# A change to a kernel

A Trainium2 kernel in raw Bass. Each change is traced through the code before it is run; then its result is given, and at the end why.

## The inputs

From the reference program:

~~~python
kernel_name = 'mk_metaformer_d1_conv_nhwc128_2ec4f1'
~~~

The reference program's inputs, by name, type and shape:

~~~text
x: float32 [4, 32, 128, 128]
L0_conv_key_w: float32 [1, 16, 16, 9, 2]
L0_conv_key_skip_w: float32 [1, 16]
L0_conv_key_skip_b: float32 [16]
L0_conv_query_w: float32 [1, 16, 16, 9, 2]
L0_conv_query_skip_w: float32 [1, 16]
L0_conv_query_skip_b: float32 [16]
L0_conv_value_w: float32 [1, 16, 16, 9, 2]
L0_conv_value_skip_w: float32 [1, 16]
L0_conv_value_skip_b: float32 [16]
L0_conv_proj_w: float32 [16, 1, 32, 17, 2]
L0_conv_proj_skip_w: float32 [16, 1]
L0_conv_proj_skip_b: float32 [1]
L0_conv_norm1_g: float32 [1]
L0_conv_norm1_b: float32 [1]
L0_conv_attn_norm_g: float32 [1]
L0_conv_attn_norm_b: float32 [1]
L0_conv_norm2_g: float32 [1]
L0_conv_norm2_b: float32 [1]
L0_conv_mixer_w1: float32 [1, 1, 32, 17, 2]
L0_conv_mixer_skip_w1: float32 [1, 1]
L0_conv_mixer_skip_b1: float32 [1]
L0_conv_mixer_norm_g1: float32 [1]
L0_conv_mixer_norm_b1: float32 [1]
L0_conv_mixer_w2: float32 [1, 1, 32, 17, 2]
L0_conv_mixer_skip_w2: float32 [1, 1]
L0_conv_mixer_skip_b2: float32 [1]
L0_conv_mixer_norm_g2: float32 [1]
L0_conv_mixer_norm_b2: float32 [1]
L0_conv_mixer_out_g: float32 [1]
L0_conv_mixer_out_b: float32 [1]
L0_ffn_W: float32 [128, 128]
L0_ffn_V: float32 [128, 128]
L0_ffn_gamma: float32 [128]
L0_ffn_beta: float32 [128]
~~~

## The kernel

This version passes the check below. Parts that the changes do not touch are left out, as marked.

~~~python
from contextlib import ExitStack
import numpy as np
import concourse.bass as bass
from concourse import mybir
F32 = mybir.dt.float32
I32 = mybir.dt.int32
ALU = mybir.AluOpType
ACT = mybir.ActivationFunctionType
AX = mybir.AxisListType
NT, H, W = 128, 128, 128
NB, TB = 4, 32
NH, HG = 16, 4
MH, MW = 32, 16
MODES = MW * 2 * MH
LH, LW = 16, 8
NF = 65
PIX = H * W
# ... lines 18 to 31 stand in the diff
GUESS = 0.5
Q = H // STEPS
CHUNKS = TB * Q
# ... lines 35 to 41 stand in the diff
ROW_AT = {n: (i, 1) for i, n in enumerate(SCALARS)}
for _i, _n in enumerate(["query_skip_w", "key_skip_w", "value_skip_w", "proj_skip_w"]):
    ROW_AT[_n] = (len(SCALARS) + NH * _i, NH)
# ... lines 45 to 48 left out
def constants():
    n = np.arange(128)
    def func(f, k):
# ... lines 52 to 58 stand in the diff
        edge[:, 0, i] = func(f, k) * half[i]
        edge[:, 1, i] = {"c": 1, "s": -1}[f] * func("s" if f == "c" else "c", k) * half[i]
# ... lines 61 to 64 left out
    modes = np.zeros((2, 64, 2, 2, 16))
    for w in range(1, 17):
        c, sn = FUNCS.index(("c", w)), FUNCS.index(("s", w))
        modes[0, c, :, 0, w - 1] = 1
        modes[0, sn, :, 1, w - 1] = -1
# ... lines 70 to 79 stand in the diff
    basis17 = np.concatenate([cw, sw[:, 1:]], 1) / 128
    fr = np.zeros((128, 128))
    fr[:64] = np.concatenate([ch.T, -sh.T], 0)
    block = np.zeros((128, 512))
    for j in range(4):
        block[32 * j:32 * j + 16, 128 * j:128 * j + 128] = 2 * cw.T[1:17]
# ... lines 86 to 92 stand in the diff
        x += p.shape[1]
    return np.concatenate(out, 1).astype(np.float32), at
CONST, CONST_AT = constants()
def metaformer(nc, t, out):
# ... lines 97 to 100 left out
    with ctx:
# ... lines 102 to 105 left out
        PS = ctx.enter_context(nc.psum_tensor("PS", [128, 8, 512], F32))
        CST = sb("CST", [128, CONST.shape[1]])
        def const(name):
# ... lines 109 to 120 stand in the diff
        BIG3 = sb("BIG3", [128, PIX])
        SML = sb("SML", [128, 2624])
        FLAG = sb("FLAG", [1, 1], I32)
        def flat(a):
            n = 1
            for k in a.shape:
                n *= k
            names = "abcde"[:len(a.shape)]
            v = a.rearrange(" ".join(names) + " -> (" + " ".join(names) + ")") if len(names) > 1 else a
            return v.unsqueeze(0)
# ... lines 131 to 143 stand in the diff
        w_key = wcp[:, 1376:1664].rearrange("n (h w v) -> n h w v", h=LH, v=2)
        w_qry = wcp[:, 1664:1952].rearrange("n (h w v) -> n h w v", h=LH, v=2)
        wy = BIG3[0:NH, 10276:11812].rearrange("n (w k h) -> n w k h", k=3, h=MH)
# ... lines 147 to 150 left out
        qk_c = SML[0:NH, 0:512].rearrange("n (k w h) -> n k w h", k=4, h=LH)
        mqt = BIG3[:, 11940:11956]
        mqn = BIG3[:, 11956:11972]
        xlow = SML[:, 0:256].rearrange("t (v w h) -> t v w h", v=2, w=LW)
# ... lines 155 to 160 stand in the diff
        gf = BIG3[:, 12416:12544]
# ... lines 162 to 166 left out
        g_s = BIG3[:, 1536:1664]
        cbd = BIG3[:, 1664:1792]
        cf = BIG3[:, 1792:1920]
# ... lines 170 to 173 left out
        ssum = BIG3[:, 2128:2144]
# ... lines 175 to 182 stand in the diff
        x_mix = BIG3[:, 5632:5632 + 512 * MIX_RING].rearrange("t (k w h) -> t k w h", k=MIX_RING, h=H)
        zt = BIG3[0:64, 0:4096].rearrange("k (t p) -> k t p", p=32)
        ta1 = BIG3[:, 4096:8192].rearrange("k (g n) -> k g n", n=H)
        y_m = BIG3[:, 8192:9216]
        ma = BIG3[:, 9216:10240]
# ... lines 188 to 202 left out
        ts = BIG3[:, 10336:11872].rearrange("t (w k h) -> t w k h", k=3, h=MH)
# ... lines 204 to 206 left out
        cft = SML[:, 1024:1152]
        acft = SML[:, 1152:1280]
        ln_r = SML[:, 1024:1152]
        ln_b = SML[:, 1152:1280]
        w_t = SML[:, 1280:1408]
        v_t = SML[:, 1408:1536]
# ... lines 213 to 220 left out
        ln_tmp = SML[:, 2496:2624].rearrange("p (k v) -> p k v", v=16)
        bn_st = SML[:, 1984:2176].rearrange("p (g c) -> p g c", c=6)
        scn = {}
        def s(name):
            if name not in scn:
                scn[name] = len(scn)
                assert len(scn) <= 54
            return sc[:, scn[name]:scn[name] + 1]
        def prm(name):
            a, n = ROW_AT[name]
            return PRM[:, a:a + n]
        def modes(a):
# ... lines 233 to 235 left out
        wy_rows = nc.dram_tensor("wy_rows", [NH, 3 * MW * MH], F32).ap()
        xn_tok = nc.dram_tensor("xn_rows", [NT, H, W], F32).ap()
        xn_row = xn_tok.rearrange("t h w -> h t w")
        sems = {}
        def S(name):
            if name not in sems:
                sems[name] = sem(name)
            return sems[name]
        def bank(k):
            return PS[:, k, :]
        cx_ps = PS[:, 0:2, :].rearrange("t a n -> t (a n)")
# ... lines 247 to 253 stand in the diff
            u, j = n // 2, n % 2
# ... lines 255 to 272 left out
                    move(e, n).then_inc(S(name + ("_act" if act else "_dve")), 1)
# ... lines 274 to 282 stand in the diff
            yield slice(31, 16, -1), v[:, 1, :, :, 1:16]
            yield slice(16, 17), v[:, 1, :, :, 0:1]
# ... lines 285 to 332 left out
        def _(sp):
            n = CONST_AT["edge"][0]
            sp.dma_start(CST[:, 0:n], t["const"][:, 0:n]).then_inc(S("basis_in"), 16)
            for c in range(XC):
# ... lines 337 to 379 stand in the diff
            for g in range(G4):
                if g >= 3:
                    sp.wait_ge(S("xa"), g - 2)
                sp.dma_start(stage[:, g % 3, :, :],
                             x_row[:, 4 * g:4 * g + 4, :]).then_inc(S(f"stage_in{g % 3}"), 16)
            for g in range(G4):
                sp.wait_ge(S("result"), g + 1)
# ... lines 387 to 393 stand in the diff
            def link(ins):
# ... lines 395 to 414 stand in the diff
            def a(part, k):
                return w_val[:, 8 * k:8 * k + 8, 1:9, part].rearrange("n h w -> n w h")
            for part in range(2):
                link(pool.tensor_scalar(wy[:, :, 1 + part, :], b(part), wv, None, ALU.mult))
            for k, lo in enumerate(lows):
# ... lines 420 to 425 left out
                for part in range(2):
                    o = wy[:, 0:LW, 1 + part, lo]
                    link(pool.tensor_scalar(tk, a(part, k), ps, None, ALU.mult))
                    pool.tensor_tensor(o, o, tk, ALU.add).then_inc(S("wy"), 1)
                    pool.wait_ge(S("wy"), 2 * k + part + 1)
            wy_re, wy_im = wy[:, :, 1, :], wy[:, :, 2, :]
# ... lines 432 to 438 stand in the diff
                    if g >= MIX_RING:
# ... lines 440 to 474 left out
        def _(pe):
            def mm(o, l, rhs, start=True, stop=True, **k):
                return pe.matmul(o, l, rhs, start=start, stop=stop, **k)
            def tr(o, i):
# ... lines 479 to 525 stand in the diff
            mm(PS[:, 4, 0:32], rx[0:64, 0, :], modes0_fn[0:64, :])
            mm(PS[:, 4, 32:64], rx[:, 16, :], modes_fn[:, 32:64])
            for k in range(1, 16):
                last = mm(PS[:, 4 + k // 8, 64 * (k % 8):64 * (k % 8) + 64], rx[:, k, :], modes_fn)
            last.then_inc(S("modes_filled"), 1)
# ... lines 531 to 544 stand in the diff
            pe.wait_ge(S("u_dve"), 3)
            pe.wait_ge(S("u_act"), 1)
            for n, (part, u) in enumerate(((0, u_rr), (1, u_ri), (1, u_ir), (0, u_ii))):
                for b in range(NB):
                    tb = slice(TB * b, TB * b + TB)
# ... lines 550 to 559 stand in the diff
                            rhs = v[:, :, 0::2, :] if a else v[:, :, 1:2, :].to_broadcast([128, 8, 2, MH])
# ... lines 561 to 591 stand in the diff
                if n % 4 == 0:
                    pe.wait_ge(S(f"z3_{i}"), n // 4 + 1)
                for p in range(4 * n, 4 * n + 4):
                    part, w = p // 16, p % 16
# ... lines 596 to 606 left out
            for g in range(32):
# ... lines 608 to 616 left out
                if g == 3:
                    pe.wait_ge(S("kap_dg"), 1)
                    mm(PS[:, 3, 0:128], ones, dg).then_inc(S("kap_filled"), 1)
# ... lines 620 to 686 left out
            for i in range(G4 + LAG_W):
# ... lines 688 to 702 left out
                if g >= 0:
# ... lines 704 to 706 left out
                    mm(bank(2 + g % 2), w_t, ln_w[:, g % 2]).then_inc(S("wx_filled"), 1)
            pe.wait_ge(S("bn"), G4)
            mm(PS[:, 7, 511:512], v_t, ones[:, 0:1]).then_inc(S("v_sum_filled"), 1)
            def sweep(n, k0, j0, turns):
                for dj in range(0 if j0 == 0 else 1, 2):
                    for g in range(GR):
                        if dj:
                            pe.wait_ge(S("state"), GR * k0 + g + 1)
                        else:
                            pe.wait_ge(S("start"), n * GR + (g + 1))
                        mm(sums(g, dj), v_t, at(y_s, g, j0) if dj else start(g)).then_inc(S("vy"), 1)
                def turn(i):
                    for dj in range(2):
                        for g in range(GR):
                            pe.wait_ge(S("state"), i * (2 * GR) + (GR * (k0 + dj) + g + 1 - GR))
                            mm(sums(g, dj), v_t, at(y_s, g, i * 2 + (j0 + dj - 1))).then_inc(S("vy"), 1)
                turns((STEPS - j0) // 2, turn)
            def judge(p):
                pe.wait_ge(S("gap"), 1)
                tr(PS[0:1, 0, 0:128], s("gap")).then_inc(S("gap_filled"), 1)
# ... lines 727 to 735 left out
        def _(act):
# ... lines 737 to 739 left out
            def root(o, i):
                roots[0] += 1
# ... lines 742 to 769 stand in the diff
            act.wait_ge(S("modes_filled"), 1)
            for part in range(2):
                for h, v in mode_parts():
                    last = act.activation(ts[:, :, 2 - 2 * part, h], v[:, :, part], ACT.Copy, scale=s("s1"))
                last.then_inc(S("ts"), 1)
# ... lines 775 to 778 left out
            act.wait_ge(S("rx_filled"), 8)
# ... lines 780 to 783 left out
            act.wait_ge(S("s_shift"), 1)
# ... lines 785 to 803 stand in the diff
                act.activation(x_mix[:, g % MIX_RING], columns(g), ACT.Copy).then_inc(S("x_mix_act"), 1)
            act.wait_ge(S("xt_in"), 16 * XC)
# ... lines 806 to 808 left out
            for g in range(32):
# ... lines 810 to 815 left out
                act.activation(a0[:, :, 4 * g:4 * g + 4],
                               PS[:, 4 + g % 4, :].rearrange("h (w t) -> h t w", w=4), ACT.Copy).then_inc(S("a0"), 1)
# ... lines 818 to 821 left out
            for i in range(G4 + LAG_M2):
                if i < G4:
                    act.wait_ge(S("u_sum"), i + 1)
                    v = four(m1, i)
                    act.activation(v, v, ACT.Gelu, bias=s("cu")).then_inc(S("m1"), 1)
# ... lines 827 to 841 left out
            for i in range(G4 + LAG_WX):
# ... lines 843 to 846 left out
                if 0 <= g < G4:
                    act.wait_ge(S("ln2_coef"), g // 4 + 1)
                    for n in range(4 * g, 4 * g + LN2_ACT[g % 2]):
                        last = act.activation(m1[:, n, :], a0[:, n, :], ACT.Identity,
                                              scale=ln_r[:, n:n + 1], bias=ln_b[:, n:n + 1])
# ... lines 852 to 866 left out
            def sweep(n, k0, j0, turns):
                for dj in range(2):
                    for g in range(GR):
                        if j0 and dj == 0:
                            act.activation(at(y_s, g, j0), wx_step[:, g, :, j0:j0 + 1, :], ACT.Sigmoid,
                                           scale=s("bs"), bias=s("bb_guess")).then_inc(S("state"), 1)
                        else:
                            act.wait_ge(S("vy_wx"), GR * (k0 + dj - 1) + g + 1)
                            act.activation(at(y_s, g, j0 + dj), sums(g, dj), ACT.Sigmoid,
                                           bias=s("bb")).then_inc(S("state"), 1)
                def turn(i):
                    for dj in range(2):
                        for g in range(GR):
                            act.wait_ge(S("vy_wx"), i * (2 * GR) + (GR * (k0 + dj - 1) + g + 1))
                            act.activation(at(y_s, g, i * 2 + (j0 + dj)), sums(g, dj),
                                           ACT.Sigmoid, bias=s("bb")).then_inc(S("state"), 1)
# ... lines 883 to 885 left out
        def _(dve):
            seq = [0]
            def link(ins):
                seq[0] += 1
                ins.then_inc(S("dve_seq"), 1)
                dve.wait_ge(S("dve_seq"), seq[0])
            TT, TS, STT = dve.tensor_tensor, dve.tensor_scalar, dve.scalar_tensor_tensor
            roots = [0]
            def ask_root(i, eps):
                TS(s("rt"), i, eps, None, ALU.add).then_inc(S("root_of"), 1)
# ... lines 896 to 898 left out
            def take_root(o, times=None):
                roots[0] += 1
                dve.wait_ge(S("root"), roots[0])
# ... lines 902 to 908 left out
            def ln_moments(c, src, rows, eps, keep):
# ... lines 910 to 919 left out
                TS(ln_tmp[:, c % 2, :], keep, eps, None, ALU.add).then_inc(S("root_of"), 1)
            def ln_coefs(c, done):
                roots[0] += 1
                dve.wait_ge(S("root"), roots[0])
                rs, b = ln_r[:, XR * c:XR * c + XR], ln_b[:, XR * c:XR * c + XR]
# ... lines 925 to 930 stand in the diff
                if c + 1 < XC:
# ... lines 932 to 940 stand in the diff
            TT(pswv, prm("proj_skip_w"), prm("value_skip_w"), ALU.mult)
            link(TT(aqk[:, 2, :], aqk[:, 2, :], wk, ALU.add))
            for part, (p, q, op) in enumerate((((0, 2), (1, 3), ALU.add), ((0, 3), (1, 2), ALU.subtract))):
# ... lines 944 to 947 left out
            link(TS(mqk[:, :, :], mqk[:, :, :], 128.0, None, ALU.mult))
# ... lines 949 to 960 stand in the diff
            dve.wait_ge(S("ts"), 2)
            for part in range(2):
# ... lines 963 to 965 left out
            TT(ts[:, :, 1, :], ts[:, :, 0, :], ts[:, :, 2, :], ALU.add).then_inc(S("ts"), 1)
# ... lines 967 to 972 stand in the diff
            TT(u_ri, mb, xb[1], ALU.mult).then_inc(S("u_dve"), 1)
# ... lines 974 to 980 stand in the diff
                tb = slice(TB * b, TB * b + TB)
                last = TS(g_c[tb, :], PS[tb, 6, 384 + TB * b:384 + TB * b + TB], sc[tb, scn["s1"]:scn["s1"] + 1],
                          None, ALU.mult)
            link(last)
            link(TT(stmp, wqk.unsqueeze(2).to_broadcast([128, NH, TB]),
                    g_c.unsqueeze(1).to_broadcast([128, NH, TB]), ALU.mult))
            dve.wait_ge(S("s_filled"), 1)
# ... lines 988 to 1035 stand in the diff
            TT(acft, cft, PS[:, 6, 384:512], ALU.mult).then_inc(S("acft"), 1)
            inv_root(s("rm"), s("x0"), EPS, prm("norm2_g"))
# ... lines 1038 to 1043 stand in the diff
            TT(zwm[:, :, 1, :], mam[:, :, 0, :], w1[:, 1], ALU.mult)
            TT(ztm[:, :, 0, :], mam[:, :, 1, :], w1[:, 1], ALU.mult)
# ... lines 1046 to 1051 left out
            dve.tensor_copy(kap, PS[:, 3, 0:NT]).then_inc(S("kap"), 1)
# ... lines 1053 to 1059 left out
            STT(o, zw.rearrange("t (w k) -> t w k", w=MW), s("f1"),
                ztmp.rearrange("t (w k) -> t w k", w=MW), ALU.mult, ALU.add).then_inc(S("z3_1"), 1)
            dve.wait_ge(S("z3_1"), 1)
            TS(z3_1[:, :, 0, :], z3_1[:, :, 2, :], -1.0, None, ALU.mult).then_inc(S("z3_1"), 1)
# ... lines 1064 to 1085 left out
            STT(dg, kap, float(W // 2), dg, ALU.mult, ALU.add).then_inc(S("rowsq"), 1)
# ... lines 1087 to 1247 left out
~~~

## The check

Each version is built for the chip and then run in the instruction-level simulator with its race detector on. The run must end, and the outputs must be finite and agree with the reference within bounds. A version can fail by a data race, a semaphore race, a deadlock, NaN or inf, wrong values, a read of memory that it has not written, or a refusal by the build. The simulator fills memory that was never written with NaN and refuses most reads of bytes that still belong to an earlier tile. The race detector takes semaphore waits and drains, with what follows from them, as order. Queue order serves between TensorE's matmuls and transposes, except in the row-tile case below; on another engine it does not order a compute instruction's write after an earlier compute instruction's read, whatever the distance. It also counts as data races, when nothing orders them, two engines on one PSUM bank and 32-partition quadrant, reads included; two matmuls from different row tiles of one tiling mode into one bank and quadrant; and two Pool instructions in which different Q7 cores both read or both write the same 16 partitions, the cores being counted from each operand's start partition. A wait on an engine's compute instruction covers its earlier compute instructions. Most reads of SBUF or PSUM bytes last written under another tensor's name are refused, padding included.

## Change 1, to the kernel above

~~~diff
--- before.py
+++ after.py
@@ -18,14 +18,17 @@
 LN_C_EPS, EPS = 1e-6, 1e-5
 XC = 8
 XR = H // XC
-LN_POOL = 9
+LN_POOL = [6, 8] + 6 * [10]
 G4 = NT // 4
 P2_T = 12
 P2_MOVE = 128
-P1_T, P1_MOVE = 7, 122
+P1_T = 4
+P1_N = NT // P1_T
 LN2_ACT = (4, 3)
 LAG_P2, LAG_M2 = 5, 7
 MIX_RING = 5
+WR_AFTER = [0, 0, 0, 0, 5, 10, 13, 16]
+XN_OUT = 4 * ["xn_0_3"] + 2 * ["xn_4_5"] + 2 * ["xn_6_7"]
 MIX_ACT = 4
 LAG_LN, LAG_TR, LAG_MV, LAG_W, LAG_WX, LAG_BN = 6, 7, 8, 9, 10, 12
 STEPS, BURN = 16, 8
@@ -35,7 +38,8 @@
 GR = NB
 TOL = 1e-5
 FUNCS = [("c", 0), ("c", 32)] + [("c", k) for k in range(1, 32)] + [("s", k) for k in range(1, 33)]
-ROWS = [("c", k) for k in range(33)] + [("s", k) for k in range(1, 33)]
+ROWS = ([("c", k) for k in range(33)] + [("s", k) for k in range(1, 33)]
+        + [("c", k) for k in range(33, 65)] + [("s", k) for k in range(33, 64)])
 SCALARS = ["norm1_g", "attn_norm_g", "attn_norm_b", "norm2_g", "norm2_b", "mixer_norm_g1",
            "mixer_norm_b1", "mixer_norm_g2", "mixer_out_g", "mixer_out_b", "mixer_skip_w1",
            "mixer_skip_b1", "mixer_skip_w2"]
@@ -52,7 +56,7 @@
         a = 2 * np.pi * n * k / 128
         return np.cos(a) if f == "c" else np.sin(a)
     half = np.array([2 ** -0.5 if f == "c" and k in (0, 32) else 1 for f, k in FUNCS])
-    basis = np.stack([func(f, k) * (2 ** -0.5 if (f, k) == ("c", 0) else 1) for f, k in ROWS], 1) / 128
+    basis = np.stack([func(f, k) * (2 ** -0.5 if f == "c" and k in (0, 64) else 1) for f, k in ROWS], 1) / 128
     gram = np.stack([func(f, k) for f, k in FUNCS[:64]], 1) / 128 * half[:64] * 16
     edge = np.zeros((128, 2, 64))
     for i, (f, k) in enumerate(FUNCS[:64]):
@@ -70,10 +74,6 @@
         modes[1, sn, :, 0, w - 1] = -1, 1
         modes[1, c, :, 1, w - 1] = -1, 1
     modes = modes.reshape(128, 64) / 16
-    modes0 = np.zeros((128, 32))
-    modes0[:64] = modes[:64, :32] * 2 ** 0.5
-    fold = np.zeros((128, 32))
-    fold[np.arange(128), np.arange(128) % 32] = 1
     aw = 2 * np.pi * np.outer(n, np.arange(17)) / 128
     cw, sw = np.cos(aw), np.sin(aw)
     col_modes = np.concatenate([cw, -sw, -sw, -cw, sw, cw], 1) / 128
@@ -86,7 +86,7 @@
         block[32 * j + 16:32 * j + 32, 128 * j:128 * j + 128] = 2 * sw.T[1:17]
     at, out, x = {}, [], 0
     for name, p in (("ident", np.eye(128)), ("basis", basis), ("gram", gram), ("edge", edge),
-                    ("modes", modes), ("modes0", modes0), ("fold", fold), ("col_modes", col_modes), ("basis17", basis17),
+                    ("modes", modes), ("col_modes", col_modes), ("basis17", basis17),
                     ("fr", fr), ("block", block), ("ones", np.ones((128, 128)))):
         at[name] = (x, p.shape[1])
         out.append(p)
@@ -109,12 +109,12 @@
             a, n = CONST_AT[name]
             return CST[:, a:a + n]
         ident, basis, gram_fn, edge_fn = const("ident"), const("basis"), const("gram"), const("edge")
-        modes_fn, modes0_fn, fold = const("modes"), const("modes0"), const("fold")
+        modes_fn = const("modes")
         col_modes, basis17 = const("col_modes"), const("basis17")
         def const_on(name, n):
             a = CONST_AT[name][0]
             return CST[:, a:a + n]
-        basis17_on, basis_on = const_on("basis17", P2_MOVE), const_on("basis", P1_MOVE)
+        basis17_on = const_on("basis17", P2_MOVE)
         fr, block_w, ones = const("fr"), const("block"), const("ones")
         BIG1 = sb("BIG1", [128, PIX])
         BIG2 = sb("BIG2", [128, PIX])
@@ -131,13 +131,14 @@
         x_t = BIG1[:, :].rearrange("t (h w) -> t h w", w=W)
         m1 = BIG1[:, :].rearrange("h (t w) -> h t w", w=W)
         y_s = BIG1[:, :].rearrange("d (q j t) -> d q j t", q=Q, t=NT)
-        u_rr, u_ri, u_ir, u_ii = [BIG1[:, 2048 * k:2048 * k + 2048].rearrange("m (n t) -> m n t", t=NT)
-                                  for k in range(4)]
+        rs = BIG1[:, :].rearrange("w (b f t) -> w b f t", b=NB, t=TB)
+        rs_f = rs.rearrange("w b f t -> w f b t")
         x_h = BIG2[:, :].rearrange("h (t w) -> h t w", w=W)
         a0 = BIG2[:, :].rearrange("h (t w) -> h t w", w=W)
+        rx = BIG2[:, 8192:12288].rearrange("f (j t) -> f j t", t=NT)
+        u_rr, u_ir, u_ri, u_ii = [tile[:, a:a + 2048].rearrange("m (n t) -> m n t", t=NT) for tile, a in (
+            (BIG2, 12288), (BIG2, 14336), (BIG2, 6144), (BIG3, 2144))]
         wr = BIG2[:, 0:6144].rearrange("p (g w k h) -> p g w k h", g=4, k=3, h=MH)
-        rx = BIG2[:, 8192:12288].rearrange("f (j t) -> f j t", t=NT)
-        rs = BIG3[:, 0:NF * NT].rearrange("w (f t) -> w f t", t=NT)
         wcp = BIG3[0:NH, 8320:8320 + 1088 + 3 * 288 + 2]
         w_proj = wcp[:, 0:1088].rearrange("n (h w v) -> n h w v", h=MH, v=2)
         w_val = wcp[:, 1088:1376].rearrange("n (h w v) -> n h w v", h=LH, v=2)
@@ -155,6 +156,8 @@
         xlow_t = SML[:, 256:512].rearrange("m (v t) -> m v t", v=2)
         edge_t = SML[0:64, 512:640]
         gx = SML[:, 640:768]
+        fold = BIG3[:, 11972:12004]
+        modes0_fn = BIG3[0:64, 12004:12036]
         row_var = SML[:, 1600:1728]
         pswv = BIG3[:, 12304:12320]
         PRM = BIG3[:, 12544:12544 + ROW_N]
@@ -175,8 +178,7 @@
         cx = BIG3[:, 14800:15824]
         sq_dump = BIG3[:, 0:1024]
         xrep = BIG3[:, 4192:10336].rearrange("p (b w k h) -> p b w k h", b=4, k=3, h=MH)
-        PROD_AT = [(BIG2, 8192), (BIG2, 9728), (BIG3, 10336), (BIG3, 2144),
-                   (BIG2, 6144), (BIG2, 11264), (BIG2, 12800), (BIG2, 14336)]
+        PROD_AT = [(BIG2, 6144 + 1536 * k) for k in range(6)] + [(BIG3, 10336), (BIG3, 2144)]
         def prod(n):
             tile, a = PROD_AT[n % 8]
             return tile[:, a:a + 1536].rearrange("p (w k h) -> p w k h", k=3, h=MH)
@@ -247,7 +249,6 @@
         y_ps = PS[:, 2:4, :].rearrange("t a n -> t (a n)")
         modes_ps = PS[:, 4:6, :].rearrange("t a n -> t (a n)")
         LN2_DVE = np.cumsum([LN2_ACT[g % 2] < 4 for g in range(G4)]).tolist()
-        P1_N = [min(P1_T, NT - P1_T * g) for g in range((NT + P1_T - 1) // P1_T)]
         P2_N = [min(P2_T, NT - P2_T * g) for g in range((NT + P2_T - 1) // P2_T)]
         X1_AT = {k: ((k - 1) // 7, 68 * ((k - 1) % 7)) for k in range(1, 16)} | {0: (2, 68), 16: (2, 102)}
         def four(x, n):
@@ -274,9 +275,8 @@
         def copy(e, o, i):
             return e.activation(o, i, ACT.Copy) if e is scalar_engine else e.tensor_copy(o, i)
         def move_rs(e, n):
-            k = P1_N[n]
-            return copy(e, rs[:, :, P1_T * n:P1_T * n + k],
-                        PS[:, n % 4, 0:NF * k].rearrange("w (t f) -> w f t", f=NF))
+            b, t = P1_T * n // TB, P1_T * n % TB
+            return copy(e, rs[:, b, :, t:t + P1_T], PS[:, n % 4, :].rearrange("w (t f) -> w f t", t=P1_T))
         def mode_parts():
             v = PS[:, 4:6, :].rearrange("t a (k s v w) -> t s w v (a k)", k=8, s=2, v=2)
             yield slice(0, 16), v[:, 0]
@@ -337,43 +337,39 @@
                 tokens = slice(XR * c, XR * c + XR)
                 sp.dma_start(x_h[:, tokens, :], x_row[:, tokens, :]).then_inc(S(f"x_in{c}"), 16)
             sp.dma_start(CST[:, n:], t["const"][:, n:]).then_inc(S("const_in"), 16)
-            for name, (a, n) in ROW_AT.items():
-                sp.dma_start(PRM[:, a:a + n], flat(t[name]).to_broadcast([128, n])).then_inc(S("prm"), 16)
-            sp.dma_start(wcp[:, 0:1088], t["proj_w"].rearrange("n o h w v -> n (o h w v)")).then_inc(S("w_in"), 16)
-            for name, a in (("value_w", 1088), ("key_w", 1376), ("query_w", 1664)):
-                sp.dma_start(wcp[:, a:a + 288], t[name].rearrange("o n h w v -> n (o h w v)")).then_inc(S("w_in"), 16)
-            sp.dma_start(wcp[:, 1952:1953], t["value_skip_w"].rearrange("o n -> n o")).then_inc(S("w_in"), 16)
-            sp.dma_start(wcp[:, 1953:1954], t["proj_skip_w"]).then_inc(S("w_in"), 16)
-            sp.dma_start(w_t, t["W"]).then_inc(S("w_in"), 16)
-            sp.dma_start(v_t, t["V"]).then_inc(S("w_in"), 16)
-            sp.dma_start(s("gamma"), t["gamma"].unsqueeze(1)).then_inc(S("w_in"), 16)
-            sp.dma_start(s("beta"), t["beta"].unsqueeze(1)).then_inc(S("w_in"), 16)
+            wr_next = 0
             for c in range(XC):
                 sp.wait_ge(S("ln_act"), c + 1)
                 sp.wait_ge(S("ln_pool"), c + 1)
                 tokens = slice(XR * c, XR * c + XR)
-                sp.dma_start(xn_row[:, tokens, :], x_h[:, tokens, :]).then_inc(S(f"xn_out{c}"), 16)
-            sp.wait_ge(S("wy3"), 2)
-            sp.dma_start(wy_rows, wy.rearrange("n w k h -> n (w k h)")).then_inc(S("wy_out"), 16)
-            sp.wait_ge(S("wy_out"), 16)
-            for c in range(3):
-                sp.wait_ge(S(f"xn_out{c}"), 16)
-            sp.wait_ge(S("gram"), 2)
-            for hg in range(NH // HG):
-                for n in range(HG):
-                    sp.dma_start(wr[TB * n:TB * n + TB, hg].rearrange("s w k h -> s (w k h)"),
-                                 wy_rows[HG * hg + n:HG * hg + n + 1, :].to_broadcast([TB, 3 * MW * MH])).then_inc(S("rep"), 16)
+                sp.dma_start(xn_row[:, tokens, :], x_h[:, tokens, :]).then_inc(S(XN_OUT[c]), 16)
+                if c == 2:
+                    sp.wait_ge(S("wy3"), 2)
+                    sp.dma_start(wy_rows, wy.rearrange("n w k h -> n (w k h)")).then_inc(S("wy_out"), 16)
+                if c == 4:
+                    sp.wait_ge(S("wy_out"), 16)
+                    sp.wait_ge(S("rs_filled"), 48 // P1_T)
+                    sp.wait_ge(S("xn_0_3"), 64)
+                for n in range(wr_next, WR_AFTER[c]):
+                    sp.dma_start(wr[TB * (n % HG):TB * (n % HG) + TB, n // HG].rearrange("s w k h -> s (w k h)"),
+                                 wy_rows[n:n + 1, :].to_broadcast([TB, 3 * MW * MH])).then_inc(S("rep_w"), 16)
+                wr_next = WR_AFTER[c]
             sp.wait_ge(S("ts"), 3)
-            sp.wait_ge(S("rx_filled"), 8)
-            sp.wait_ge(S("edge_t_filled"), 1)
             for b in range(NB):
                 for n in range(HG):
                     sp.dma_start(xrep[TB * n:TB * n + TB, b].rearrange("s w k h -> s (w k h)"),
-                                 ts[TB * b:TB * b + TB].rearrange("t w k h -> t (w k h)")).then_inc(S("rep"), 16)
-            sp.wait_ge(S("s_filled"), 1)
+                                 ts[TB * b:TB * b + TB].rearrange("t w k h -> t (w k h)")).then_inc(S("rep_x_01" if b < 2 else "rep_x_23"), 16)
+            for name in ("mixer_w1", "mixer_w2"):
+                a, n = ROW_AT[name]
+                sp.dma_start(PRM[:, a:a + n], flat(t[name]).to_broadcast([128, n])).then_inc(S("mixer_in"), 16)
+            sp.wait_ge(S("xn_0_3"), 64)
+            sp.wait_ge(S("xn_4_5"), 32)
+            sp.wait_ge(S("xn_6_7"), 32)
+            sp.wait_ge(S("rx_filled"), 8)
+            sp.wait_ge(S("edge_t_filled"), 1)
             for c in range(XC):
-                sp.wait_ge(S(f"xn_out{c}"), 16)
-            for c in range(XC):
+                if c % 2 == 0:
+                    sp.wait_ge(S("gram"), c // 2 + 1)
                 rows = slice(XR * c, XR * c + XR)
                 sp.dma_start(x_t[:, rows, :], xn_tok[:, rows, :]).then_inc(S("xt_in"), 16)
             sp.wait_ge(S("ma"), 1)
@@ -387,7 +383,6 @@
                 sp.dma_start(out_row[:, 4 * g:4 * g + 4, :],
                              a0[:, 4 * g:4 * g + 4, :]).then_inc(S("stored"), 16)
             sp.wait_ge(S("stored"), 16 * G4)
-        SMALL_IN = 10
         @block.gpsimd
         def _(pool):
             seq = [0]
@@ -395,20 +390,12 @@
                 seq[0] += 1
                 ins.then_inc(S("pool_seq"), 1)
                 pool.wait_ge(S("pool_seq"), seq[0])
-            for c in range(XC):
-                if c == XC - 2:
-                    pool.wait_ge(S("w_in"), 16 * SMALL_IN)
-                    for k, (wt, part) in enumerate(((w_qry, 0), (w_qry, 1), (w_key, 0), (w_key, 1))):
-                        last = pool.tensor_copy(qk_c[:, k, :, :], wt[:, :, 1:9, part].rearrange("n h w -> n w h"))
-                    last.then_inc(S("qk_c"), 1)
-                pool.wait_ge(S("ln_coef"), c + 1)
-                for n in range(XR * c, XR * c + LN_POOL):
-                    last = pool.tensor_scalar(x_h[:, n, :], x_h[:, n, :], ln_r[:, n:n + 1],
-                                              ln_b[:, n:n + 1], ALU.mult, ALU.add)
-                last.then_inc(S("ln_pool"), 1)
-            pool.memset(gf, 0.0).then_inc(S("gf_zero"), 1)
+            pool.wait_ge(S("w_in"), 16 * 6)
             wv, ps = wcp[:, 1952:1953], wcp[:, 1953:1954]
             lows = [slice(0, 8), slice(24, 32)]
+            for k, (wt, part) in enumerate(((w_qry, 0), (w_qry, 1), (w_key, 0), (w_key, 1))):
+                last = pool.tensor_copy(qk_c[:, k, :, :], wt[:, :, 1:9, part].rearrange("n h w -> n w h"))
+            last.then_inc(S("qk_c"), 1)
             def b(part, lo=None, w=MW):
                 v = w_proj[:, :, 1:1 + w, part] if lo is None else w_proj[:, lo, 1:1 + w, part]
                 return v.rearrange("n h w -> n w h")
@@ -432,7 +419,14 @@
             link(pool.tensor_tensor(wy[:, :, 0, :], wy_re, wy_im, ALU.add))
             pool.tensor_scalar(wy[:, :, 0, :], wy[:, :, 0, :], -1.0, None, ALU.mult).then_inc(S("wy3"), 1)
             pool.tensor_tensor(wy_im, wy_im, wy_re, ALU.subtract).then_inc(S("wy3"), 1)
-            pool.wait_ge(S("prod"), NH)
+            for c in range(XC):
+                pool.wait_ge(S("ln_coef"), c + 1)
+                for n in range(XR * c, XR * c + LN_POOL[c]):
+                    last = pool.tensor_scalar(x_h[:, n, :], x_h[:, n, :], ln_r[:, n:n + 1],
+                                              ln_b[:, n:n + 1], ALU.mult, ALU.add)
+                last.then_inc(S("ln_pool"), 1)
+            pool.memset(gf, 0.0).then_inc(S("gf_zero"), 1)
+            pool.wait_ge(S("prod"), 2 * NH)
             pool.wait_ge(S("xt_in"), 16 * XC)
             for g in range(32):
                 if g % MIX_ACT != MIX_ACT - 1:
@@ -479,47 +473,44 @@
                 n = i.partition_size() if callable(i.partition_size) else i.partition_size
                 return pe.matmul(o, i, ident[0:n, 0:n], is_transpose=True, start=True, stop=True)
             def gram(b, q0, q1):
-                tb = slice(TB * b, TB * b + TB)
                 for q in range(q0, q1):
-                    for j in range(4):
-                        v = x_h[:, tb, 4 * q + j]
-                        last = mm(PS[TB * j:TB * j + TB, 7, tb], v, v, q == 0, q == W // 4 - 1, skip_group_check=True)
-                if q1 == W // 4:
+                    v = rs[:, b, 4 * q:4 * q + 4, :].rearrange("w f t -> w (f t)")
+                    last = mm(PS[:, 7, 128 * b:128 * b + 128], v, v, q == 0, q == 31)
+                if q1 == 32:
                     last.then_inc(S("gram"), 1)
             pe.wait_ge(S("basis_in"), 16)
+            pe.wait_ge(S("ffn_in"), 16 * 4)
+            pe.wait_ge(S("qk_c"), 1)
+            for k in range(4):
+                tr(PS[:, 4, 16 * k:16 * k + 16], qk_c[:, k, :, :])
+            tr(PS[:, 5, 0:128], w_t)
+            tr(PS[:, 5, 128:256], v_t).then_inc(S("wt_filled"), 1)
             for c in range(XC):
                 pe.wait_ge(S("ln_act"), c + 1)
                 pe.wait_ge(S("ln_pool"), c + 1)
-                for n in range(XR * c, XR * c + XR):
-                    g, j = n // P1_T, n % P1_T
-                    if j == 0 and g >= 4:
-                        pe.wait_ge(S("rs"), g - 3)
-                    last = mm(PS[:, g % 4, NF * j:NF * j + P1_MOVE], x_h[:, n, :], basis_on)
-                    if j == P1_N[g] - 1:
-                        last.then_inc(S("rs_filled"), 1)
-                if c >= 2:
-                    gram((c - 2) // 2, 16 * (c % 2), 16 * (c % 2) + 16)
-                if c == XC - 2:
-                    pe.wait_ge(S("w_in"), 16 * SMALL_IN)
-                    pe.wait_ge(S("qk_c"), 1)
-                    for k in range(4):
-                        tr(PS[:, 4, 16 * k:16 * k + 16], qk_c[:, k, :, :])
-                    tr(PS[:, 5, 0:128], w_t)
-                    tr(PS[:, 5, 128:256], v_t).then_inc(S("wt_filled"), 1)
+                for n in range(4 * c, 4 * c + 4):
+                    if n >= 4:
+                        pe.wait_ge(S("rs"), n - 3)
+                    for j in range(P1_T):
+                        last = mm(PS[:, n % 4, 128 * j:128 * j + 128], x_h[:, P1_T * n + j, :], basis)
+                    last.then_inc(S("rs_filled"), 1)
+                if c >= 4:
+                    pe.wait_ge(S("rs"), 8)
+                    gram(0, 8 * c - 32, 8 * c - 24)
             pe.wait_ge(S("const_in"), 16)
             pe.wait_ge(S("vr"), 1)
             mm(PS[:, 6, 0:1], row_var, ones[:, 0:1]).then_inc(S("v0_filled"), 1)
-            pe.wait_ge(S("rs"), len(P1_N))
+            pe.wait_ge(S("rs"), P1_N)
             for j in range(8):
                 if j >= 4:
                     emptied(pe, "rx", j - 3)
                 for half in range(2):
                     o = PS[64 * half:64 * half + 64, j % 4, :]
                     f = 32 * half + 4 * j
-                    last = mm(o, gram_fn, rs[:, f:f + 4, :])
+                    last = mm(o, gram_fn, rs_f[:, f:f + 4])
                 last.then_inc(S("rx_filled"), 1)
             for k in range(2):
-                last = mm(PS[0:64, 6, 384:512], edge_fn[:, 64 * k:64 * k + 64], rs[:, 32 * k + 32, :], k == 0, k == 1)
+                last = mm(PS[0:64, 6, 384:512], edge_fn[:, 64 * k:64 * k + 64], rs[:, :, 32 * k + 32, :], k == 0, k == 1)
             last.then_inc(S("edge_t_filled"), 1)
             pe.wait_ge(S("wt"), 1)
             emptied(pe, "rx", 8)
@@ -531,14 +522,15 @@
             def low_gram(j0, j1):
                 for j in range(j0, j1):
                     f = rx[0:64 if j == 0 else 128, j, :]
-                    mm(PS[:, 7, 128:256], f, f, j == 0, False)
+                    mm(PS[:, 0, 0:128], f, f, j == 0, False)
             low_gram(0, 14)
             pe.wait_ge(S("xlow"), 1)
             tr(PS[:, 6, 0:128], xlow[:, 0, :, :])
             tr(PS[:, 6, 128:256], xlow[:, 1, :, :]).then_inc(S("xlow_filled"), 1)
             low_gram(14, 32)
             pe.wait_ge(S("edge_t"), 1)
-            mm(PS[:, 7, 128:256], edge_t, edge_t, False, True).then_inc(S("g_filled"), 1)
+            mm(PS[:, 0, 0:128], edge_t, edge_t, False, True).then_inc(S("g_filled"), 1)
+            gram(1, 0, 12)
             pe.wait_ge(S("g_s"), 1)
             tr(PS[:, 6, 384:512], g_s).then_inc(S("g_t_filled"), 1)
             pe.wait_ge(S("t0"), 1)
@@ -550,10 +542,10 @@
                     last = mm(PS[tb, 5, :], xlow_t[:, part, tb], u[:, :, tb], n == 0, n == 3,
                               skip_group_check=True)
             last.then_inc(S("s_filled"), 1)
-            def attend(hg):
-                pe.wait_ge(S("prod"), HG * (hg + 1))
-                for a in range(2):
-                    for k in range(2):
+            def attend(hg, ks=(0, 1)):
+                for k in ks:
+                    pe.wait_ge(S("prod"), 2 * HG * hg + HG * (k + 1))
+                    for a in range(2):
                         for b in range(NB):
                             tb = slice(TB * b, TB * b + TB)
                             v = prod(4 * hg + b)[:, 8 * k:8 * k + 8]
@@ -561,31 +553,39 @@
                             last = mm(PS[tb, 2 + k, :], prob_t[:, hg, tb], rhs, hg == 0 and a == 0,
                                       hg == 3 and a == 1, skip_group_check=True)
                 return last
-            gram(3, 0, 32)
+            gram(1, 12, 32)
+            gram(2, 0, 14)
             pe.wait_ge(S("prob"), 1)
             for k in range(4):
                 last = tr(PS[:, 4, 128 * k:128 * k + 128], prob[:, 4 * k:4 * k + 4, :])
             last.then_inc(S("pt_filled"), 1)
+            gram(2, 14, 26)
             pe.wait_ge(S("prob_t"), 1)
-            pe.wait_ge(S("gx"), 1)
-            for b in range(NB):
-                tb = slice(TB * b, TB * b + TB)
-                last = mm(PS[tb, 6, 256:288], fold, gx[:, tb])
-            last.then_inc(S("gf_filled"), 1)
             attend(0).then_inc(S("prod_used"), 1)
-            pe.wait_ge(S("gf"), 1)
             pe.wait_ge(S("cbd"), 1)
             tr(PS[:, 6, 0:128], cbd).then_inc(S("c_filled"), 1)
+            gram(2, 26, 32)
+            gram(3, 0, 6)
             attend(1).then_inc(S("prod_used"), 1)
             pe.wait_ge(S("cft"), 1)
-            tr(PS[:, 6, 128:256], cft)
-            mm(PS[:, 6, 256:384], cft, gf).then_inc(S("k1_filled"), 1)
+            tr(PS[:, 6, 128:256], cft).then_inc(S("cf_filled"), 1)
             for k in range(2):
                 last = mm(bank(k), cft, t0[:, 512 * k:512 * k + 512])
             last.then_inc(S("cx_filled"), 1)
+            gram(3, 6, 20)
             attend(2).then_inc(S("prod_used"), 1)
-            attend(3)
-            mm(PS[0:1, 6, 0:1], ones[0:1, 0:1], ones[0:1, 0:1]).then_inc(S("y_filled"), 1)
+            gram(3, 20, 32)
+            attend(3, [0])
+            pe.wait_ge(S("gx"), 1)
+            pe.wait_ge(S("cf"), 1)
+            for b in range(NB):
+                tb = slice(TB * b, TB * b + TB)
+                last = mm(PS[tb, 6, 0:32], fold, gx[:, tb])
+            last.then_inc(S("gf_filled"), 1)
+            attend(3, [1])
+            mm(PS[0:1, 6, 128:129], ones[0:1, 0:1], ones[0:1, 0:1]).then_inc(S("y_filled"), 1)
+            pe.wait_ge(S("gf"), 1)
+            mm(PS[:, 6, 256:384], cft, gf).then_inc(S("k1_filled"), 1)
             pe.wait_ge(S("dg"), 1)
             mm(PS[:, 6, 384:512], ones, dg).then_inc(S("bc_filled"), 1)
             def transposes(i, z3, n, zb):
@@ -742,28 +742,42 @@
                 act.wait_ge(S("root_of"), roots[0])
                 act.activation(o, i, ACT.Sqrt).then_inc(S("root"), 1)
             def spectra(c):
-                for n in range(len(P1_N)):
-                    if (P1_T * n + P1_N[n] - 1) // XR == c:
-                        act.wait_ge(S("rs_filled"), n + 1)
-                        move_rs(act, n).then_inc(S("rs"), 1)
-            for c in range(XC):
-                root(ln_r[:, XR * c:XR * c + XR], ln_tmp[:, c % 2, :])
-                act.wait_ge(S("ln_coef"), c + 1)
-                for n in range(XR * c + LN_POOL, XR * c + XR):
-                    last = act.activation(x_h[:, n, :], x_h[:, n, :], ACT.Identity,
-                                          scale=ln_r[:, n:n + 1], bias=ln_b[:, n:n + 1])
-                last.then_inc(S("ln_act"), 1)
-                if c:
-                    spectra(c - 1)
+                for n in range(4 * c, 4 * c + 4):
+                    act.wait_ge(S("rs_filled"), n + 1)
+                    move_rs(act, n).then_inc(S("rs"), 1)
+            for name, a, n, src in (
+                    ("w_in", 0, 1088, t["proj_w"].rearrange("n o h w v -> n (o h w v)")),
+                    ("w_in", 1088, 288, t["value_w"].rearrange("o n h w v -> n (o h w v)")),
+                    ("w_in", 1376, 288, t["key_w"].rearrange("o n h w v -> n (o h w v)")),
+                    ("w_in", 1664, 288, t["query_w"].rearrange("o n h w v -> n (o h w v)")),
+                    ("w_in", 1952, 1, t["value_skip_w"].rearrange("o n -> n o")),
+                    ("w_in", 1953, 1, t["proj_skip_w"])):
+                act.dma_start(wcp[:, a:a + n], src).then_inc(S(name), 16)
+            act.dma_start(w_t, t["W"]).then_inc(S("ffn_in"), 16)
+            act.dma_start(v_t, t["V"]).then_inc(S("ffn_in"), 16)
+            act.dma_start(s("gamma"), t["gamma"].unsqueeze(1)).then_inc(S("ffn_in"), 16)
+            act.dma_start(s("beta"), t["beta"].unsqueeze(1)).then_inc(S("ffn_in"), 16)
+            for name, (a, n) in ROW_AT.items():
+                if n <= NH:
+                    act.dma_start(PRM[:, a:a + n], flat(t[name]).to_broadcast([128, n])).then_inc(S("prm"), 16)
             act.wait_ge(S("wt_filled"), 1)
             act.activation(aqk.rearrange("m k n -> m (k n)"), PS[:, 4, 0:64], ACT.Copy)
             act.activation(w_t, PS[:, 5, 0:128], ACT.Copy)
             act.activation(v_t, PS[:, 5, 128:256], ACT.Copy).then_inc(S("wt"), 1)
+            root(ln_r[:, 0:XR], ln_tmp[:, 0, :])
+            for c in range(XC):
+                act.wait_ge(S("ln_coef"), c + 1)
+                for n in range(XR * c + LN_POOL[c], XR * c + XR):
+                    last = act.activation(x_h[:, n, :], x_h[:, n, :], ACT.Identity,
+                                          scale=ln_r[:, n:n + 1], bias=ln_b[:, n:n + 1])
+                last.then_inc(S("ln_act"), 1)
+                if c + 1 < XC:
+                    root(ln_r[:, XR * (c + 1):XR * (c + 2)], ln_tmp[:, (c + 1) % 2, :])
+                if c:
+                    spectra(c - 1)
             spectra(XC - 1)
             root(s("s1"), s("rt"))
-            for c in (4, 5):
-                act.wait_ge(S(f"xn_out{c}"), 16)
-            act.wait_ge(S("gram"), 3)
+            act.wait_ge(S("xn_4_5"), 32)
             empty(act, "rx", 0, 8, move_rx)
             act.wait_ge(S("s1"), 1)
             act.wait_ge(S("wy_out"), 16)
@@ -785,19 +799,24 @@
             act.activation(prob, scr, ACT.Exp).then_inc(S("s_exp"), 1)
             act.wait_ge(S("pt_filled"), 1)
             act.activation(prob_t.rearrange("p g t -> p (g t)"), bank(4), ACT.Copy).then_inc(S("prob_t"), 1)
-            act.wait_ge(S("gram"), 4)
-            act.activation(gx, PS[:, 7, 0:NT], ACT.Copy).then_inc(S("gx"), 1)
-            act.wait_ge(S("gf_filled"), 1)
-            act.wait_ge(S("gf_zero"), 1)
-            for b in range(NB):
-                tb = slice(TB * b, TB * b + TB)
-                last = act.activation(gf[tb, tb], PS[tb, 6, 256:288], ACT.Copy)
-            last.then_inc(S("gf"), 1)
             load_table(ACT.Sqrt)
             act.wait_ge(S("cx_filled"), 1)
             act.activation(cx, cx_ps, ACT.Copy).then_inc(S("cx"), 1)
             act.wait_ge(S("cx"), 1)
             act.activation(sq_dump, cx, ACT.Square, accum_out=s("p_cx")).then_inc(S("p_cx"), 1)
+            act.wait_ge(S("gram"), 4)
+            for i in range(4):
+                q = slice(TB * i, TB * i + TB)
+                last = act.activation(gx[q, :].rearrange("p (b t) -> p b t", b=NB),
+                                      PS[q, 7, :].rearrange("p (b i t) -> p b i t", b=NB, i=4)[:, :, i, :],
+                                      ACT.Copy, scale=256.0)
+            last.then_inc(S("gx"), 1)
+            act.wait_ge(S("gf_filled"), 1)
+            act.wait_ge(S("gf_zero"), 1)
+            for b in range(NB):
+                tb = slice(TB * b, TB * b + TB)
+                last = act.activation(gf[tb, tb], PS[tb, 6, 0:32], ACT.Copy)
+            last.then_inc(S("gf"), 1)
             act.wait_ge(S("ma"), 1)
             act.activation(ztmp, ma, ACT.Square, accum_out=s("p_ma")).then_inc(S("p_ma"), 1)
             def mix_columns(g):
@@ -925,6 +944,8 @@
                 link(dve.reciprocal(rs, rs))
                 STT(b, ln_tmp[:, 2 + c % 2, :], -0.5, rs, ALU.mult, ALU.mult).then_inc(S(done), 1)
                 dve.wait_ge(S(done), c + 1)
+            dve.wait_ge(S("basis_in"), 16)
+            dve.tensor_reduce(fold, ident.rearrange("p (i t) -> p t i", t=TB), AX.X, ALU.add)
             dve.wait_ge(S("x_in0"), 16)
             ln_moments(0, x_h, range(XR), LN_C_EPS, row_var)
             for c in range(XC):
@@ -932,9 +953,12 @@
                     dve.wait_ge(S(f"x_in{c + 1}"), 16)
                     ln_moments(c + 1, x_h, range(XR), LN_C_EPS, row_var)
                 ln_coefs(c, "ln_coef")
+            dve.wait_ge(S("const_in"), 16)
+            TS(modes0_fn, modes_fn[0:64, 0:32], 2 ** 0.5, None, ALU.mult)
             link(TT(row_var, row_var, ln_r, ALU.mult))
             TT(row_var, row_var, ln_r, ALU.mult).then_inc(S("vr"), 1)
             dve.wait_ge(S("wt"), 1)
+            dve.wait_ge(S("prm"), 16 * (len(ROW_AT) - 2))
             wq, wk = prm("query_skip_w"), prm("key_skip_w")
             TT(wqk, wq, wk, ALU.mult)
             TT(aqk[:, 0, :], aqk[:, 0, :], wq, ALU.add)
@@ -949,12 +973,10 @@
             link(TS(mqn, mqk[:, 1, :], -1.0, None, ALU.mult))
             dve.wait_ge(S("v0_filled"), 1)
             link(TS(s("v0"), PS[:, 6, 0:1], 1.0 / H, None, ALU.mult))
-            dve.wait_ge(S("prm"), 16 * len(ROW_AT))
+            dve.wait_ge(S("prm"), 16 * (len(ROW_AT) - 2))
             inv_root(s("s1"), s("v0"), EPS, prm("norm1_g"))
             dve.tensor_copy(s("x0"), s("s1")).then_inc(S("s1"), 1)
-            for c in (4, 5):
-                dve.wait_ge(S(f"xn_out{c}"), 16)
-            dve.wait_ge(S("gram"), 3)
+            dve.wait_ge(S("xn_4_5"), 32)
             empty(dve, "rx", 0, 8, move_rx)
             dve.wait_ge(S("edge_t_filled"), 1)
             dve.tensor_copy(edge_t, PS[0:64, 6, 384:512]).then_inc(S("edge_t"), 1)
@@ -967,6 +989,8 @@
             dve.wait_ge(S("xlow_filled"), 1)
             dve.tensor_copy(xlow_t.rearrange("m v t -> m (v t)"), PS[:, 6, 0:256]).then_inc(S("m_low"), 1)
             dve.wait_ge(S("m_low"), 1)
+            dve.wait_ge(S("xn_0_3"), 64)
+            dve.wait_ge(S("xn_6_7"), 32)
             mb = mqk[:, 0, :].unsqueeze(2).to_broadcast([128, NH, NT])
             xb = [xlow_t[:, k, :].unsqueeze(1).to_broadcast([128, NH, NT]) for k in range(2)]
             TT(u_rr, mb, xb[0], ALU.mult).then_inc(S("u_dve"), 1)
@@ -974,7 +998,7 @@
             mb = mqk[:, 1, :].unsqueeze(2).to_broadcast([128, NH, NT])
             TT(u_ir, mb, xb[0], ALU.mult).then_inc(S("u_dve"), 1)
             dve.wait_ge(S("g_filled"), 1)
-            TS(g_s, PS[:, 7, 128:128 + NT], s("s1"), None, ALU.mult).then_inc(S("g_s"), 1)
+            TS(g_s, PS[:, 0, 0:NT], s("s1"), None, ALU.mult).then_inc(S("g_s"), 1)
             dve.wait_ge(S("g_t_filled"), 1)
             dve.memset(cbd, 0.0)
             for b in range(NB):
@@ -988,48 +1012,53 @@
             link(TT(scr, stmp, PS[:, 5, :].rearrange("t (n s) -> t n s", s=TB), ALU.add))
             link(dve.tensor_reduce(smax, scr, AX.X, ALU.max))
             TT(scr, scr, smax.unsqueeze(2).to_broadcast([128, NH, TB]), ALU.subtract).then_inc(S("s_shift"), 1)
-            def products(hg, b0=0, b1=NB):
+            def products(hg, k0=0, b0=0, b1=None):
                 if hg >= 2:
                     dve.wait_ge(S("prod_used"), hg - 1)
-                for b in range(b0, b1):
-                    TT(prod(4 * hg + b), xrep[:, b], wr[:, hg], ALU.mult).then_inc(S("prod"), 1)
-            dve.wait_ge(S("rep"), 16 * 32)
-            products(0, 0, 1)
+                for k in range(k0, 2):
+                    w = slice(8 * k, 8 * k + 8)
+                    for b in range(b0 if k == k0 else 0, NB if k or b1 is None else b1):
+                        TT(prod(4 * hg + b)[:, w], xrep[:, b, w], wr[:, hg, w], ALU.mult).then_inc(S("prod"), 1)
+                    if b1 is not None:
+                        return
+            dve.wait_ge(S("rep_w"), 16 * NH)
+            dve.wait_ge(S("rep_x_01"), 32 * HG)
+            products(0, 0, 0, 2)
             dve.wait_ge(S("s_exp"), 1)
             link(dve.tensor_reduce(ssum, prob, AX.X, ALU.add))
             link(dve.reciprocal(ssum, ssum))
             TT(prob, prob, ssum.unsqueeze(2).to_broadcast([128, NH, TB]), ALU.mult).then_inc(S("prob"), 1)
             dve.wait_ge(S("prob"), 1)
-            products(0, 1)
+            dve.wait_ge(S("rep_x_23"), 32 * HG)
+            products(0, 0, 2)
             link(TT(stmp, prob, pswv.unsqueeze(2).to_broadcast([128, NH, TB]), ALU.mult))
             link(dve.tensor_reduce(c32, stmp.rearrange("t n s -> t s n"), AX.X, ALU.add))
             for b in range(NB):
                 tb = slice(TB * b, TB * b + TB)
                 last = dve.tensor_copy(cbd[tb, tb], c32[tb, :])
             last.then_inc(S("cbd"), 1)
-            for c in (3, 6, 7):
-                dve.wait_ge(S(f"xn_out{c}"), 16)
-            dve.wait_ge(S("gram"), 4)
             products(1)
             dve.wait_ge(S("c_filled"), 1)
             STT(cft, PS[:, 6, 0:NT], s("s1"), ident, ALU.mult, ALU.add).then_inc(S("cft"), 1)
+            dve.wait_ge(S("cf_filled"), 1)
+            dve.tensor_copy(cf, PS[:, 6, 128:256]).then_inc(S("cf"), 1)
+            products(2)
+            products(3)
+            dve.wait_ge(S("y_filled"), 1)
+            TT(ma, cx, y_ps, ALU.add).then_inc(S("ma"), 1)
+            dve.wait_ge(S("cf"), 1)
             dve.wait_ge(S("k1_filled"), 1)
-            link(dve.tensor_copy(cf, PS[:, 6, 128:256]))
             link(TT(k1x, PS[:, 6, 256:384], cf, ALU.mult))
             link(dve.tensor_reduce(s("q"), k1x, AX.X, ALU.add))
             link(TS(s("q"), s("q"), 1.0 / PIX, None, ALU.mult))
-            products(2)
-            products(3)
             dve.wait_ge(S("p_cx"), 1)
             link(STT(s("q"), s("p_cx"), -2.0, s("q"), ALU.mult, ALU.add))
-            dve.wait_ge(S("y_filled"), 1)
-            TT(ma, cx, y_ps, ALU.add).then_inc(S("ma"), 1)
-            link(dve.tensor_copy(y_m, y_ps))
             dve.wait_ge(S("ma"), 1)
             dve.wait_ge(S("p_ma"), 1)
             link(STT(s("va"), s("p_ma"), 2.0, s("q"), ALU.mult, ALU.add))
             inv_root(s("al"), s("va"), EPS, prm("attn_norm_g"))
             TS(dg, ident, s("al"), None, ALU.mult).then_inc(S("dg"), 1)
+            link(dve.tensor_copy(y_m, y_ps))
             link(TT(s("x0"), s("al"), s("al"), ALU.mult))
             link(TT(s("x0"), s("x0"), s("va"), ALU.mult))
             dve.wait_ge(S("bc_filled"), 1)
@@ -1038,6 +1067,7 @@
             link(TT(s("kappa"), s("rm"), prm("mixer_skip_w1"), ALU.mult))
             TS(dg, ident, s("kappa"), None, ALU.mult).then_inc(S("kap_dg"), 1)
             TT(s("sm"), s("rm"), s("al"), ALU.mult)
+            dve.wait_ge(S("mixer_in"), 32)
             w1 = prm("mixer_w1").rearrange("t (h w v) -> t v w h", v=2, w=17)[:, :, 1:17, :]
             mam, zwm, ztm, ym = modes(ma), modes(zw), modes(ztmp), modes(y_m)
             TT(zwm[:, :, 0, :], mam[:, :, 0, :], w1[:, 0], ALU.mult)
~~~

### Trace

1. Hunks in order.
- Constants: `LN_POOL` becomes a list, `P1_T = 4`, `P1_N = 32`, `WR_AFTER`, `XN_OUT`; `ROWS` grows to 128 functions; `modes0` and `fold` leave `CONST`.
- Layout: `rs` moves to all of BIG1; the `u_*` tiles move to BIG2 12288, 14336, 6144 and BIG3 2144; `fold` is BIG3 11972:12004, `modes0_fn` 12004:12036; `PROD_AT` slots are BIG2 6144+1536k (k<6), BIG3 10336, 2144.
- `move_rs`: PSUM bank n%4 into `rs[:, b, :, t:t+4]`.
- SP: small loads leave; merged `xn_*` semaphores; `wr` loads interleaved on `rep_w`; `xrep` on `rep_x_01`/`rep_x_23`; `mixer_in`; `x_t` loads gated by `gram`.
- Pool: weights first, LN loop afterwards; `prod` wait 32.
- PE: `gram` on `rs` into bank 7; `low_gram` to bank 0; `attend` split by k; fold into bank 6 0:32; `cf_filled`.
- ACT: small DMAs, LN reorder, `gx`/`gf` later.
- DVE: builds `fold` and `modes0_fn`; split `products`; `cf`; `y_m` later.

2. Shapes. `ROWS` has 33+32+32+31 = 128 entries, so each P1 matmul writes 128 columns, four to a bank of 512. `move_rs` n=0: b=0, t=0; n=9: b=1, t=4; n=31: b=3, t=28. The `gram` operand `rs[:, b, 4q:4q+4, :]` is 128 contiguous elements. Indices 0..64 of `ROWS` are unchanged, so `rs_f[:, f:f+4]` (f up to 60) and `32k+32` (32, 64) pick the old functions.

3. Gram values. Each basis column has squared norm 64/128² = 1/256; k=0 and k=64 reach it through 2^-0.5. `scale=256.0` restores the gram. The diagonal blocks i of bank 7 go to `gx[q]`, and `fold` sums them over i. The algebra agrees.

4. Start-up order. ACT: DMAs, then `wt_filled`. PE needs `ffn_in` 64 and `qk_c`; Pool gives `qk_c` after `w_in` 96 (six DMAs). Pool's weight block depends on nothing later, so SP's `wy3` wait at c=2 is met. PE's `rs` wait n-3 at chunk c needs ACT `spectra(c-1)`, which follows `ln_act` c+1 and needs only PE chunk c-1. No cycle here.

5. Semaphore counts. `xn_0_3` 64, `xn_4_5` 32, `xn_6_7` 32, `rep_w` 256, `rep_x_*` 128 = 32·HG, `mixer_in` 32: all waits are full totals. `prm` is 16·(len−2), which holds if only `mixer_w1` and `mixer_w2` exceed NH; the lines that add them are left out. `prod`: 2+6 for hg 0, 8 each after, total 32. `attend` waits 8hg+4(k+1), and the order is k=0 b0..3, then k=1, as required.

6. `wr` over BIG2 0:6144 is `x_h` tokens 0..47. First load at c=4 follows `rs_filled` 12 (tokens 0..47), `xn_0_3` 64 and the `ln_*` waits. DVE `ln_moments` reads are ordered through `ln_coef` and `ln_act`. Closed.

7. `x_t` over `rs`. Rows 16c cover BIG1 2048c, block b=c//2; wait `gram` c//2+1 matches, and `rx_filled` 8, `edge_t_filled` cover the other readers. `rep_x`, which DVE needs before `prob`, is issued before these waits, so `gram(2)` and `gram(3)` completing late causes no cycle.

8. `xrep` (BIG3 4192:10336) lost three waits. It overlaps `wcp` (8320:10274) and `wy` (from 10276). SP itself waited `wy3` 2 and `wy_out` 16, which cover Pool's reads and the `wy_rows` DMA. `rs` no longer lives in BIG3. Closed by those two waits.

9. `rx` over tokens 64..95. ACT and DVE wait `xn_4_5` 32. PE's reads of `x_h` are covered by `rx_filled`, so dropping `gram` 3 is safe.

10. `u_*`. `u_rr` and `u_ir` lie over tokens 96..127, `u_ri` over 48..63; DVE waits `xn_0_3` and `xn_6_7` first. `u_ii` at BIG3 2144:4192 is written on ACT in lines left out; `ssum` ends at 2144 and `xrep` starts at 4192, so neighbours are clear. `prod(0)` 6144:7680 over `u_ri` and `prod(1)` 7680:9216 over `rx` come after `s_filled`, which covers PE's reads of both. Slots 4, 5 and 7 likewise; slot 6 over `ts` follows both `rep_x` waits.

11. `fold` and `modes0_fn`. They sit between `mqn` (ends 11972) and `pswv` (12304). Are they signalled? Neither has its own increment, but `vr` comes later on DVE and PE waits `vr` before both reads. `modes0_fn[0:64, :]` on 64 partitions is legal. Other tiles in 11972:12036 would be in lines left out.

12. Bank 0. `low_gram` starts after `emptied(pe, "rx", 8)`; j==0 carries start. DVE reads it after `g_filled`; the `cx` matmuls follow `cft`, later on DVE. Whether `t0` uses bank 0 is in lines left out.

13. Bank 7. Groups run b=0,1,2,3 strictly one after another: (1: 0-12, 12-32), (2: 0-14, 14-26, 26-32), (3: 0-6, 6-20, 20-32). The Trainium skill, "PSUM — Partial Sum Buffer", states that a start clears the bank's bits and not its data, so finished groups survive. ACT reads after `gram` 4. With K=128 there are no row tiles.

14. Bank 6, access by access.
- `tr(cbd)` 0:128 follows `cbd`; DVE reads after `c_filled`; `tr(cft)` follows `cft`; DVE copies `cf` after `cf_filled`.
- Fold matmuls wait `gx` and `cf`, then increment `gf_filled`.
- ACT then reads `PS[tb, 6, 0:32]` for b=0..3 and increments `gf`.
- PE next runs `attend(3, [1])`, which waits only `prod` 32, then `mm(PS[0:1, 6, 128:129], ...)` with `y_filled`, and only after that `pe.wait_ge(S("gf"), 1)`.

Is the one-element write ordered against ACT's read of `PS[0:32, 6, 0:32]`? Both touch bank 6, quadrant 0. Before the change `pe.wait_ge(S("gf"), 1)` stood ahead of this matmul. Now PE has waited on `gx` (before ACT's `gf` copies), `cf` and `prod` 32. DVE's `products(3)` waits `prod_used` 2 only, with no `gf` on its path. So ACT's read does not precede the write. In the other direction ACT waits `gf_filled` and `gf_zero`, both earlier than the `y_filled` matmul. No order exists either way. The Trainium skill, "PSUM — Partial Sum Buffer", states that two engines on one bank and quadrant collide even at disjoint columns, and the check counts that as a race. Columns 128:129 against 0:32 do not rescue it.

15. Remaining. `k1` matmul follows `gf`; DVE reads it after `k1_filled`; the `bc` matmul follows `dg`, after those reads. `y_m` copy of `y_ps` now follows `dg`; some later PE writes to banks 2:4 are in lines left out, and `acft` comes after the linked copy. ACT's `ztmp` step still waits `ma`. `ma` needs `cx` ordered for DVE: `y_filled` follows PE's `gx` wait, which follows ACT's `cx`. Closed.

16. Weighing. Counts, shapes and values agree, and no cycle appears. The fault found is step 14: PE's write to `PS[0:1, 6, 128:129]` and ACT's `gf` reads of bank 6, quadrant 0, have no semaphore path between them on any schedule. The run should reach that point and the race detector should report a PSUM bank conflict.

Verdict before the run: it fails with a data race (chance of passing: 17 in 100).

### Result

The version failed with a data race.

~~~text
PsumBankConflict: PSUM bank conflict (core 0): PE WRITE(PS) and the earlier Activation READ(PS) both use PSUM bank 6, partitions 0-31, and nothing orders them: the earlier instruction is Activation instruction #165 and engine PE is only synchronized with Activation instructions through #164.
Prior Instruction I-2991 : ACT Activation wait:S[gf_zero]>=1 out=[dt.float32@BIG3_set+12416:[[16384, 32], [1, 32]]] in=[dt.float32@PS_set+3072:[[4096, 32], [1, 32]], 0, 1, 0] func=ActivationFunctionType.Copy 
Current Instruction I-1214 :  PE Matmult out=[dt.float32@PS_set+3200:[[4096, 1], [1, 1]]] in=[dt.float32@CST_set+1287:[[1415, 1], [1, 1]], dt.float32@CST_set+1287:[[1415, 1], [1, 1]]] start_tensor_calc=True stop_tensor_calc=True tile_size=(32, 32) tile_position=(0, 0)  update:S[y_filled]++1
~~~

## Trying a fix

Step 14 found it: Activation #165 is the first `gf` copy, reading PS+3072; PE's `y_filled` write is at PS+3200, 3072+128. PE's `gx` wait covers Activation only through #164. The repair here puts `gf` before that write, while leaving `attend(3, [1])` ahead.

~~~diff
--- before.py
+++ after.py
@@ -584,6 +584,6 @@
             last.then_inc(S("gf_filled"), 1)
             attend(3, [1])
+            pe.wait_ge(S("gf"), 1)
             mm(PS[0:1, 6, 128:129], ones[0:1, 0:1], ones[0:1, 0:1]).then_inc(S("y_filled"), 1)
-            pe.wait_ge(S("gf"), 1)
             mm(PS[:, 6, 256:384], cft, gf).then_inc(S("k1_filled"), 1)
             pe.wait_ge(S("dg"), 1)
~~~

`gf` is raised by the last of ACT's four copies, so both the marker matmul and the `k1` matmul now follow every read. ACT reaches it through `gf_filled` and Pool's `gf_zero`, neither of which needs `y_filled`, so no cycle appears. No count or address moves. The remaining risk is a later fault that this race hid, likely around reused tiles in left-out lines. Chance of passing: 77 in 100.

The patched version passed the check.

The run confirms the cure in the simulator; the patched version was not run on a chip. The patch removes the race and adds little order beyond it. It gives up an overlap: the marker, and DVE's `ma` through `y_filled`, now wait for the `gf` copies, while `attend(3, [1])` still goes ahead. Bank 0, whose ACT read through `cx_ps` precedes `gx`, would be another place for the marker, untested.

## Why change 1 failed

The rule that decides the case stands in the check and in the Trainium skill, "PSUM — Partial Sum Buffer": two engines on one bank and quadrant collide even at disjoint columns. Before the change, PE's `pe.wait_ge(S("gf"), 1)` stood ahead of the marker matmul.

On a chip, where the two overlap in time, the same page gives a `PSUM_COLLISION` error and mostly wrong data for the reader, here `gf`.

The trace in hindsight. Step 14 decided it, and the run bore it out; steps 4 and 5 hold on the absence of a cycle and on the `prod` counts. Steps 5 (`prm` count), 10 (`u_ii`), 11, 12 (`t0`) and 15 (later writes to banks 2:4) rested on left-out lines. The patched version differs from the failing one only in the order of two PE lines, so these doubts are settled for the simulator's check. The trace named no second fault, and none showed.

To carry over. When instructions are reordered around a wait, look at every PSUM access that now comes before the wait, one-element signalling matmuls included. Check that something still orders it against other engines' accesses, reads included, to the same PSUM bank and quadrant; disjoint columns do not separate them.
